# A change to a kernel

A Trainium2 kernel in raw Bass. Each change is traced through the code before it is run; then its result is given, and at the end why.

## The inputs

From the reference program:

~~~python
kernel_name = 'mk_gnn_preln_d1_gnn_r32_a978c8'
~~~

The reference program's inputs, by name, type and shape:

~~~text
x: float32 [3125, 64]
src: int32 [100000]
dst: int32 [100000]
edge_attr_64: float32 [100000, 64]
L0_gnn_enc_node_w: float32 [64, 64]
L0_gnn_enc_node_b: float32 [64]
L0_gnn_enc_edge_w: float32 [64, 64]
L0_gnn_enc_edge_b: float32 [64]
L0_gnn_ln_g: float32 [4, 64]
L0_gnn_ln_b: float32 [4, 64]
L0_gnn_mlp1_w: float32 [4, 64, 128]
L0_gnn_mlp1_b: float32 [4, 128]
L0_gnn_mlp_ln_g: float32 [4, 128]
L0_gnn_mlp_ln_b: float32 [4, 128]
L0_gnn_mlp2_w: float32 [4, 128, 64]
L0_gnn_mlp2_b: float32 [4, 64]
L0_gnn_t: float32 [4]
~~~

## The kernel

This version passes the check below. Parts that the changes do not touch are left out, as marked.

~~~python
import concourse.bass as bass
from concourse import mybir
from contextlib import ExitStack
F32 = mybir.dt.float32
BF16 = mybir.dt.bfloat16
I32 = mybir.dt.int32
U32 = mybir.dt.uint32
ALU = mybir.AluOpType
ACT = mybir.ActivationFunctionType
AX = mybir.AxisListType
N, H, E, L = 3125, 64, 100000, 4
H2 = 2 * H
MSG_EPS, DEN_EPS, LN_EPS = 1e-07, 1e-16, 1e-05
ROUND = 12582912.0
FAR = -1.0e30
P = 128
SUB = 4
CH = P * SUB
NCH = 98
HALF = NCH * CH
HALF_AT = E - HALF
assert HALF_AT <= HALF and NCH % 2 == 0 and HALF_AT % SUB == 0
CUT_COL = (HALF_AT - 1) - (NCH - 1) * CH
assert 0 <= CUT_COL < CH
NP, NK = 125, 25
assert NP * NK == N
WIDTHS = (3, 4, 4, 4, 4, 4, 2)
GW = max(WIDTHS)
GROUPS = [(sum(WIDTHS[:j]), w) for j, w in enumerate(WIDTHS)]
assert sum(WIDTHS) == NK
NG = len(GROUPS)
ECOLS = E // NP
HB = 10
NHB = ECOLS // HB
assert NHB % 2 == 0 and NHB * HB == ECOLS and NHB <= NCH - 4
SB = 500
NSB = E // SB
assert NSB * SB == E
EMPTY_ROW = 2 * HALF
PRE = 2
RING = 4
USES = [len(range(b, NCH, RING)) for b in range(RING)]
NPAIR = NCH // 2
PRING = 7
PUSES = NPAIR // PRING
assert PUSES * PRING == NPAIR
PAHEAD = PRING - 1
M_STORES = ((NPAIR + 1) // 2, NPAIR // 2)
HOT_AT = 2
assert HOT_AT + NHB + 5 < NCH
def program(nc, x, src, dst, attr, enc_w, enc_b, edge_w, edge_b, ln_g, ln_b, w1, b1, g1, bb1, w2, b2, t, out):
    ctx = ExitStack()
    with ctx:
        ctx.enter_context(nc.allow_non_contiguous_dma(reason="columns of parameters"))
        def sb(name, shape, dt=F32):
            return ctx.enter_context(nc.sbuf_tensor(name, shape, dt))
        def pb(name, shape, dt=F32):
            return ctx.enter_context(nc.psum_tensor(name, shape, dt))
        def sem(name):
            return ctx.enter_context(nc.semaphore(name))
        z_rows = nc.dram_tensor("z_rows", (N, H), F32, kind="Internal").ap()
        sw_rows = nc.dram_tensor("sw_rows", (2 * HALF + 1, 2 * H), F32, kind="Internal").ap()
        max_cols = nc.dram_tensor("max_cols", (H, HALF), F32, kind="Internal").ap()
        attr_cols = nc.dram_tensor("attr_cols", (NPAIR, P, 2 * CH), F32, kind="Internal").ap()
        rank_of = nc.dram_tensor("rank_of", (E,), I32, kind="Internal").ap()
        src_sorted = nc.dram_tensor("src_sorted", (E, 1), I32, kind="Internal").ap()
        dst_sorted = nc.dram_tensor("dst_sorted", (E, 1), I32, kind="Internal").ap()
        attr_sorted = nc.dram_tensor("attr_sorted", (E, H), F32, kind="Internal").ap()
# ... lines 69 to 79 left out
        b2_all = sb("b2_all", [NP, L, H])
# ... lines 81 to 96 left out
        def two(name, shape, dt=F32):
            return [sb(f"{name}{s}", shape, dt) for s in range(2)]
        attr_in = two("attr_in", [P, SUB, 2, H])
        attr_pair = [sb(f"attr_pair{b}", [P, 2 * CH]) for b in range(PRING)]
# ... lines 101 to 104 left out
        M = two("M", [P, 2 * CH + 1])
        S = two("S", [P, CH])
        W = two("W", [P, CH])
# ... lines 108 to 121 left out
        z = sb("z", [NP, NK, H])
        hres = sb("hres", [NP, NK, H])
        x_in = sb("x_in", [NP, NK, H])
        agg = two("agg", [NP, GW, H])
# ... lines 126 to 129 left out
        y_hat = two("y_hat", [NP, GW, H2])
        hid_t = two("hid_t", [H2, GW * NP])
        sq2, sum2, sd2 = two("sq2_", [NP, GW, H]), two("sum2_", [NP, GW]), two("sd2_", [NP, GW])
        rs2 = two("rs2_", [NP, GW])
        w1_mean = sb("w1_mean", [H + 1, L])
        w2_mean = sb("w2_mean", [H2, L])
        b2_mean = sb("b2_mean", [NP, L])
        eps_col = sb("eps_col", [P, 1])
        dst_win = sb("dst_win", [NCH, 2, CH + 1], I32)
        fall_sb = sb("fall_sb", [NCH, 2, CH], BF16)
        dst_cols = sb("dst_cols", [NP, ECOLS], I32)
        dst_f = sb("dst_f", [NP, ECOLS])
        hi_f = sb("hi_f", [NP, ECOLS])
        hi_b = sb("hi_b", [NP, ECOLS], BF16)
        lo_b = sb("lo_b", [NP, ECOLS], BF16)
        count_i = sb("count_i", [NP, NP], I32)
        count_b = sb("count_b", [NP, NP], BF16)
        hot_hi = two("hot_hi", [NP, HB, NP], BF16)
        hot_lo = two("hot_lo", [NP, HB, NK], BF16)
        hist = sb("hist", [NP, NK])
        hist_sum = sb("hist_sum", [NP, 1])
        cum = sb("cum", [NP, NK])
        scr = sb("scr", [NP, NK])
        scr2 = sb("scr2", [NP, NK])
        quad = sb("quad", [NP, NK])
        seam_j = sb("seam_j", [1, 4])
        kept_max = sb("kept_max", [P, NCH])
# ... lines 157 to 175 left out
        rank_row = sb("rank_row", [1, SB], I32)
        rank_cols = sb("rank_cols", [NP, ECOLS], I32)
        src_cols = sb("src_cols", [NP, ECOLS], I32)
        move_attr = sb("move_attr", [NP, H])
        move_rank = sb("move_rank", [NP, 1], I32)
# ... lines 181 to 187 left out
        pA = pb("pA", [P, CH])
        pH = pb("pH", [P, CH])
        pX = [pb(f"pX{s}", [P, CH]) for s in range(2)]
        pR = [pb(f"pR{s}", [P, CH]) for s in range(2)]
        pT = [pb(f"pT{s}", [P, CH]) for s in range(2)]
        def messages_bank(c, first_layer):
            return pX[c % 2] if first_layer else (pX + [pA])[c % 3]
        def falls_bank(c, first_layer):
            return pR[c % 2] if first_layer else (pR + [pH])[c % 3]
        par_in = sem("par_in")
        dst_in = sem("dst_in")
        x_loaded = sem("x_loaded")
        consts = sem("consts")
        dve_consts = sem("dve_consts")
        fall_ready, zero_stored = sem("fall_ready"), sem("zero_stored")
        src_in, src_f_ready, idx_tp, idx_ready = (sem(n) for n in ("src_in", "src_f_ready", "idx_tp", "idx_ready"))
        hot_ready, hot_used, hist_done, cum_step, cum_mm = (sem(n) for n in ("hot_ready", "hot_used", "hist_done", "cum_step", "cum_mm"))
        seam_known, seam_k_known, rows_known = sem("seam_known"), sem("seam_k_known"), sem("rows_known")
        order_step, order_tp, order_known = sem("order_step"), sem("order_tp"), sem("order_known")
        block_in, block_seen, rank_summed, rank_mm, rank_ready, rank_stored, rank_base, rank_base_mm = (
            sem(n) for n in ("block_in", "block_seen", "rank_summed", "rank_mm", "rank_ready", "rank_stored", "rank_base", "rank_base_mm"))
        cols_in, move_in, move_ready, moved, move_free, resorted_in = (
            sem(n) for n in ("cols_in", "move_in", "move_ready", "moved", "move_free", "resorted_in"))
        enc_in, enc_tp, enc_sb, enc_mm, enc_out = (sem(n) for n in ("enc_in", "enc_tp", "enc_sb", "enc_mm", "enc_out"))
        z_linear, z_ready, z_stored = sem("z_linear"), sem("z_ready"), sem("z_stored")
        layer_par = sem("layer_par")
        attr_loaded = [sem(f"attr_loaded{s}") for s in range(2)]
        cols_loaded = [sem(f"cols_loaded{b}") for b in range(PRING)]
        cols_stored = [sem(f"cols_stored{b}") for b in range(PRING)]
# ... lines 217 to 245 left out
        hid_done = sem("hid_done")
        o_mm = sem("o_mm")
        hres_done = sem("hres_done")
        sd2_done = sem("sd2_done")
        sum1_done, sum2_done = sem("sum1_done"), sem("sum2_done")
        out_ready, out_stored = sem("out_ready"), sem("out_stored")
        sp_passed, pool_passed, pe_passed, act_passed = (sem(f"{n}_passed") for n in ("sp", "pool", "pe", "act"))
        N_PAR = 2 + 9 + 4 + 2
        def done(turn):
            return turn + (1 + PRE)
        def value(engine, v):
            return v if isinstance(v, int) else engine.snap(v)
        def attr_t(c):
            return attr_pair[(c // 2) % PRING][:, (c % 2) * CH:(c % 2 + 1) * CH]
        def edge_rows(ap, h, first):
            return ap[bass.ds(first, CH), :].rearrange("(p t) c -> p t c", t=SUB)
        block = ctx.enter_context(nc.Block())
        @block.sync
        def _(sp):
            sp.dma_start(x_in[:, :, :], x.rearrange("(p k) c -> p k c", k=NK)).then_inc(x_loaded, 16)
            def load_windows(table, signal):
                for h in range(2):
                    first = h * HALF_AT
                    sp.dma_start(dst_win[:, h, 1:], table[first:first + HALF].rearrange("(q j) -> q j", j=CH)).then_inc(signal, 16)
                    tail = table[first:first + HALF - CH].rearrange("(q j) -> q j", j=CH)
                    sp.dma_start(dst_win[1:NCH, h, 0:1], tail[:, CH - 1:CH]).then_inc(signal, 16)
                sp.dma_start(seam_dst[:, :], table[HALF_AT - 1:HALF_AT + 1][None, :].to_broadcast([H, 2])).then_inc(signal, 16)
            def load_src(table, signal):
                for h in range(2):
                    sp.dma_start(src_win[:, h, :], table[h * HALF_AT:h * HALF_AT + HALF].rearrange("(q j) -> q j", j=CH)).then_inc(signal, 16)
            load_windows(dst, dst_in)
            load_src(src, src_in)
            sp.dma_start(dst_cols[:, :], dst.rearrange("(p c) -> p c", c=ECOLS)).then_inc(cols_in, 16)
            sp.wait_ge(order_known, 1)
            unsorted = sp.value_load(unsorted_i[0:1, 0:1], min_val=0, max_val=1)
            with sp.If(unsorted != 0):
                sp.sem_inc(rank_stored, 16)
                for sweep in range(2):
                    with sp.Fori(0, NSB) as b:
                        turn = sp.snap(b + sweep * NSB)
                        sp.wait_ge(block_seen, turn + 1)
                        sp.sem_inc(sp_passed, 1)
                        sp.dma_start(dst_all[:, :], dst[bass.ds(b * SB, SB)][None, :].to_broadcast([NP, SB])).then_inc(block_in, 16)
                        if sweep:
                            sp.wait_ge(rank_ready, b + 1)
                            sp.sem_inc(sp_passed, 1)
                            sp.dma_start(rank_of[bass.ds(b * SB, SB)][None, :], rank_row[:, :]).then_inc(rank_stored, 16)
                sp.wait_ge(rank_stored, 16 * (NSB + 1))
                sp.dma_start(rank_cols[:, :], rank_of.rearrange("(p c) -> p c", c=ECOLS)).then_inc(cols_in, 16)
                sp.dma_start(src_cols[:, :], src.rearrange("(p c) -> p c", c=ECOLS)).then_inc(cols_in, 16)
                with sp.Fori(0, ECOLS) as c:
                    sp.wait_ge(move_free, c + 1)
                    sp.sem_inc(sp_passed, 1)
                    sp.dma_start(move_attr[:, :], attr.rearrange("(p c) h -> p c h", c=ECOLS)[:, bass.ds(c, 1), :].rearrange("p o h -> p (o h)")).then_inc(move_in, 16)
                sp.wait_ge(move_free, ECOLS + 1)
                sp.wait_ge(src_in, 32)
                load_windows(dst_sorted.rearrange("e o -> (e o)"), resorted_in)
# ... lines 303 to 306 left out
            def load_attr(table, c):
                for h in range(2):
                    sp.dma_start(attr_in[c % 2][:, :, h, :], edge_rows(table, h, h * HALF_AT + c * CH)).then_inc(attr_loaded[c % 2], 16)
            def load_cols(q):
                sp.dma_start(attr_pair[q % PRING][:, :], attr_cols[q, :, :]).then_inc(cols_loaded[q % PRING], 16)
            def store_m(g0, q):
                sp.wait_ge(m_done, done(g0 + 2 * q + 1))
                sp.dma_start(max_cols[:, 2 * q * CH:2 * (q + 1) * CH], M[q % 2][H:P, 1:2 * CH + 1]).then_inc(m_stored[q % 2], 16)
            def store_sw(g0, c):
                sp.wait_ge(back_sb, 2 * g0 + 2 * (c + 1 + PRE))
                sp.dma_start(sw_rows[2 * c * CH:2 * (c + 1) * CH, :].rearrange("(p e) c -> p (e c)", e=2 * SUB),
                             sw_out[c % 2][:, :, :, :, :].rearrange("p h t s c -> p (h t s c)")).then_inc(sw_stored[c % 2], 16)
# ... lines 319 to 337 left out
            def store_z(j):
                k0, w = GROUPS[j]
                sp.dma_start(z_rows.rearrange("(p k) c -> p k c", k=NK)[:, k0:k0 + w, :], z[:, k0:k0 + w, :]).then_inc(z_stored, 16)
# ... lines 341 to 348 left out
            def next_layer(g0):
                for c in range(NCH):
                    if c % 2 == 0:
                        sp.wait_ge(x_mm, done(g0 + (c - 1)))
                        load_cols((c // 2 + PAHEAD) % NPAIR)
                    if c >= 2:
                        store_sw(g0, c - 2)
# ... lines 356 to 452 left out
        def _(act):
            for h in range(2):
                rows = slice(h * H, h * H + H)
                act.dma_start(edge_b2[rows, :], edge_b[:, None]).then_inc(par_in, 16)
            act.dma_start(t_all[:, :], t[None, :].to_broadcast([P, L])).then_inc(par_in, 16)
            act.dma_start(enc_wb[0:H, :], enc_w).then_inc(par_in, 16)
            act.dma_start(enc_wb[H:H + 1, :], enc_b[None, :]).then_inc(par_in, 16)
# ... lines 460 to 464 left out
            for all_, dram in ((lng_all, ln_g), (lnb_all, ln_b)):
                act.dma_start(all_[:, 0:L - 1, :], dram[None, 1:L, :].to_broadcast([NP, L - 1, H])).then_inc(par_in, 16)
                act.dma_start(all_[:, L - 1:L, :], dram[None, 0:1, :].to_broadcast([NP, 1, H])).then_inc(par_in, 16)
            act.dma_start(b2_all[:, :, :], b2[None, :, :].to_broadcast([NP, L, H])).then_inc(par_in, 16)
            act.wait_ge(dve_consts, 1)
            for h in range(2):
                rows = slice(h * H, h * H + H)
                act.dma_start(edge_w2[rows, rows], edge_w).then_inc(par_in, 16)
            act.wait_ge(enc_in, 1)
            act.activation(scr2[:, :], scr[:, :], ACT.Sqrt, bias=eps_col[0:NP, :]).then_inc(enc_in, 1)
            for j, (k0, w) in enumerate(GROUPS):
                act.wait_ge(enc_tp, j + 1)
                if j >= 2:
                    act.wait_ge(enc_mm, j - 1)
                act.activation(node_t[j % 2][0:H, 0:w * NP], (pA, pH)[j % 2][0:H, 0:w * NP], ACT.Copy).then_inc(enc_sb, 1)
            act.sem_inc(r_done, PRE)
            act.sem_inc(u_done, PRE)
# ... lines 482 to 489 left out
            def layer(l, first_layer=False):
                act.wait_ge(layer_par, l + 1)
                g0, q0 = value(act, l * NCH), value(act, l * (NCH // 2))
                def attr_to_sb(c):
                    act.wait_ge(attr_tp, done(c))
                    q = c // 2
                    if q >= PRING and c % 2 == 0:
                        act.wait_ge(cols_stored[q % PRING], 16 * (q // PRING))
                        act.wait_ge(x_mm, done(2 * (q - PRING) + 1))
                    act.activation(attr_t(c), pA[:, :], ACT.Copy).then_inc(attr_sb, 1)
                def messages(c):
                    s = c % 2
                    act.wait_ge(x_mm, done(g0 + c))
                    act.wait_ge(rex_done, done(g0 + (c - 2)))
                    act.activation(r[s][:, :], messages_bank(c, first_layer)[:, :], ACT.Relu, bias=edge_b2[:, :]).then_inc(r_done, 1)
                    act.wait_ge(r_done, done(g0 + c))
                    act.activation(u[s][:, :], r[s][:, :], ACT.Copy, scale=t_now[:, 0:1]).then_inc(u_done, 1)
                    act.activation(messages_bank(c, first_layer)[:, :], r[s][:, :], ACT.Copy, scale=t_now[:, 0:1]).then_inc(u_ps_done, 1)
                def exps(c):
                    act.wait_ge(dm_done, done(g0 + c))
                    act.activation(decay[c % 2][:, :], falls_bank(c, first_layer)[:, :], ACT.Exp).then_inc(decay_done, 1)
                    act.wait_ge(um_done, done(g0 + c))
                    act.activation(messages_bank(c, first_layer)[:, :], messages_bank(c, first_layer)[:, :], ACT.Exp).then_inc(ex_done, 1)
                def copy_out(c):
                    act.wait_ge(sw_stored[c % 2], q0 * 16 + (c // 2 + 1) * 16)
                    act.wait_ge(back_tp, done(g0 + c))
                    for b in range(2):
                        act.activation(sw_out[c % 2][:, :, 2 * b:2 * b + 2, :, :].rearrange("p h t s c -> p (t s) h c"),
                                       pT[b][:, :].rearrange("p (a h c) -> p a h c", a=4, h=2), ACT.Copy).then_inc(back_sb, 1)
                if first_layer:
                    attr_to_sb(0)
                for c in range(NCH):
                    messages(c)
                    if first_layer and c + 1 < NCH:
                        attr_to_sb(c + 1)
                    if c >= 1:
                        copy_out(c - 1)
                    exps(c)
                copy_out(NCH - 1)
                act.wait_ge(seam_max, l + 1)
                act.activation(seam_e[:, :], seam_m[:, :], ACT.Exp).then_inc(seam_exp, 1)
                act.activation(set_sqrt[:, :], eps_col[0:1, :], ACT.Sqrt)
                G0 = value(act, l * NG)
                def to_sb(j):
                    act.wait_ge(node_tp, done(G0 + j))
                    act.wait_ge(y_mm, done(G0 + (j - 2)))
                    w = GROUPS[j][1]
                    act.activation(node_t[j % 2][0:H, 0:w * NP], (pA, pH)[j % 2][0:H, 0:w * NP], ACT.Copy).then_inc(node_t_sb, 1)
                def deviation1(j):
                    act.wait_ge(y_mm, done(G0 + j))
                    w = GROUPS[j][1]
                    for k in range(w):
                        last = act.activation(sq1[j % 2][:, k, :], pX[j % 2][0:NP, k * H2:(k + 1) * H2], ACT.Square,
                                              accum_out=sum1[j % 2][:, k:k + 1])
                    last.then_inc(sum1_done, 1)
                    act.wait_ge(sum1_done, G0 + (j + 1))
                    act.activation(sd1[j % 2][:, 0:w], sum1[j % 2][:, 0:w], ACT.Sqrt, bias=eps_col[0:NP, :],
                                   scale=1.0 / H2).then_inc(sd1_done, 1)
                def deviation2(j):
                    act.wait_ge(hres_done, done(G0 + j))
                    k0, w = GROUPS[j]
                    for k in range(w):
                        last = act.activation(sq2[j % 2][:, k, :], hres[:, k0 + k, :], ACT.Square,
                                              accum_out=sum2[j % 2][:, k:k + 1])
                    last.then_inc(sum2_done, 1)
                    act.wait_ge(sum2_done, G0 + (j + 1))
                    act.activation(sd2[j % 2][:, 0:w], sum2[j % 2][:, 0:w], ACT.Sqrt, bias=eps_col[0:NP, :],
                                   scale=1.0 / H).then_inc(sd2_done, 1)
                def hidden(j):
                    act.wait_ge(hat_tp, done(G0 + j))
                    act.wait_ge(o_mm, done(G0 + (j - 2)))
                    w = GROUPS[j][1]
                    act.activation(hid_t[j % 2][:, 0:w * NP], pT[j % 2][:, 0:w * NP], ACT.Relu,
                                   bias=bb1_now[:, :], scale=g1_now[:, :]).then_inc(hid_done, 1)
                def relu_z(j):
                    act.wait_ge(z_linear, G0 + (j + 1))
                    act.sem_inc(act_passed, 1)
                    k0, w = GROUPS[j]
                    act.activation(z[:, k0:k0 + w, :], z[:, k0:k0 + w, :], ACT.Relu).then_inc(z_ready, 1)
# ... lines 569 to 587 left out
        def _(pe):
# ... lines 589 to 610 left out
            with pe.If(unsorted != 0):
                pe.wait_ge(rank_base, 1)
                pe.matmul(pH[0:NP, 0:1], below[:, :], row_count[:, :], start=True, stop=True).then_inc(rank_base_mm, 1)
                with pe.Fori(0, NSB) as b:
                    pe.wait_ge(rank_summed, b + 1)
# ... lines 616 to 628 left out
            def layer(l, first_layer=False):
# ... lines 630 to 638 left out
                def attr_to_channels(c):
                    pe.wait_ge(attr_loaded[c % 2], 32 * (c // 2 + 1))
                    if c >= 1:
                        pe.wait_ge(attr_sb, c)
                    for t4 in range(SUB):
                        last = pe.transpose(pA[:, t4:CH:SUB], attr_in[c % 2][:, t4, :, :].rearrange("p h c -> p (h c)"), ident[:, :])
                    last.then_inc(attr_tp, 1)
                def falls(c):
                    pe.wait_ge(decay_done, done(g0 + (c - banks)))
                    for h in range(2):
                        pe.matmul(falls_bank(c, first_layer)[h * H:(h + 1) * H, :], chunk_sel[:, c:c + 1].to_broadcast([NCH, H]), fall_sb[:, h, :],
                                  start=True, stop=True)
                def add_edges(c):
                    if first_layer:
                        pe.wait_ge(attr_sb, c + 1)
                    else:
                        pe.wait_ge(cols_loaded[(c // 2) % PRING], value(pe, (l - 1) * (16 * PUSES)) + 16 * (c // 2 // PRING + 1))
                    pe.wait_ge(sw_done, done(g0 + (c - banks)))
                    pe.matmul(messages_bank(c, first_layer)[:, :], edge_w2[:, :], attr_t(c), start=True, stop=False, skip_group_check=True)
                def add_nodes(c):
                    pe.wait_ge(gathered[c % RING], value(pe, l * (128 * USES[c % RING])) + 128 * (c // RING + 1))
                    for t4 in range(SUB):
                        last = pe.matmul(messages_bank(c, first_layer)[:, t4:CH:SUB], zsrc[c % RING][:, t4, :, :].rearrange("p h c -> p (h c)"), ident[:, :],
                                         start=False, stop=(t4 == SUB - 1), skip_group_check=True)
                    last.then_inc(x_mm, 1)
                def back(c):
                    pe.wait_ge(sw_done, done(g0 + c))
                    for b in range(2):
                        pe.wait_ge(back_sb, 2 * g0 + 2 * c + (2 * PRE + b - 1))
                        for t4 in range(2 * b, 2 * b + 2):
                            for n, scanned in enumerate((S, W)):
                                at = ((t4 % 2) * 2 + n) * P
                                last = pe.transpose(pT[b][:, at:at + P], scanned[c % 2][:, t4:CH:SUB], ident[:, :])
                    last.then_inc(back_tp, 1)
                hist_mm = dict(skip_group_check=True)
                def count_nodes(n):
                    pe.wait_ge(hot_ready, n + 1)
                    for col in range(HB):
                        last = pe.matmul(pH[0:NP, 0:NK], hot_hi[n % 2][:, col, :], hot_lo[n % 2][:, col, :],
                                         start=False, stop=False, **hist_mm)
                    last.then_inc(hot_used, 1)
                if first_layer:
                    attr_to_channels(0)
                    pe.matmul(pH[0:NP, 0:NK], zeros_b[:, :], zeros_b[:, 0:NK], start=True, stop=False, **hist_mm)
                falls(0)
                add_edges(0)
                if first_layer:
                    for c in range(NCH):
                        add_nodes(c)
                        if c + 1 < NCH:
                            attr_to_channels(c + 1)
                        if c >= 1:
                            back(c - 1)
                        if 0 <= c - 1 - HOT_AT < NHB:
                            count_nodes(c - 1 - HOT_AT)
                        if c - 1 - HOT_AT == NHB:
                            pe.matmul(pH[0:NP, 0:NK], zeros_b[:, :], zeros_b[:, 0:NK], start=False, stop=True,
                                      **hist_mm).then_inc(hist_done, 1)
                        if c - 1 - HOT_AT == NHB + 1:
                            pe.wait_ge(cum_step, 1)
                            pe.matmul(pH[0:NP, 64:65], below[:, :], hist_sum[:, :], start=True, stop=True).then_inc(cum_mm, 1)
                        if c - 1 - HOT_AT == NHB + 2:
                            pe.wait_ge(cum_step, 2)
                            pe.matmul(pH[0:NP, 128:128 + NP], seam_col[:, 0:1].to_broadcast([NP, NP]), ident[0:NP, 0:NP],
                                      start=True, stop=True).then_inc(cum_mm, 1)
                        if c - 1 - HOT_AT == NHB + 3:
                            pe.wait_ge(cum_step, 3)
                            pe.transpose(pH[0:1, 256:256 + NP], seam_kp[:, :], ident[0:NP, 0:NP]).then_inc(cum_mm, 1)
                        if c + 1 < NCH:
                            falls(c + 1)
# ... lines 709 to 725 left out
                pe.sem_inc(pe_passed, 1)
                pe.matmul(pT[0][0:NP, 0:H], seam_agg[:, 2:3].to_broadcast([H, NP]), ident[0:H, 0:H], start=True, stop=True).then_inc(seam_tp, 1)
                G0 = value(pe, l * NG)
                def to_channels(j):
                    k0, w = GROUPS[j]
                    pe.wait_ge(agg_done, done(G0 + j))
                    pe.wait_ge(node_t_sb, done(G0 + (j - 2)))
                    pe.sem_inc(pe_passed, 1)
                    for k in range(w):
                        last = pe.transpose((pA, pH)[j % 2][0:H, k * NP:(k + 1) * NP], agg[j % 2][:, k, :], ident[0:NP, 0:NP])
                    last.then_inc(node_tp, 1)
                def linear1(j):
                    k0, w = GROUPS[j]
                    pe.wait_ge(node_t_sb, done(G0 + j))
                    pe.wait_ge(y_hat_done, done(G0 + (j - 2)))
                    for k in range(w):
                        last = pe.matmul(pX[j % 2][0:NP, k * H2:(k + 1) * H2], node_t[j % 2][:, k * NP:(k + 1) * NP],
                                         w1_now[:, :], start=True, stop=True)
                    last.then_inc(y_mm, 1)
                def hat_to_channels(j):
                    k0, w = GROUPS[j]
                    pe.wait_ge(y_hat_done, done(G0 + j))
                    if j >= 2:
                        pe.wait_ge(hid_done, done(G0 + (j - 2)))
                    for k in range(w):
                        last = pe.transpose(pT[j % 2][:, k * NP:(k + 1) * NP], y_hat[j % 2][:, k, :], ident[0:NP, 0:NP])
                    last.then_inc(hat_tp, 1)
                def linear2(j):
                    k0, w = GROUPS[j]
                    pe.wait_ge(hid_done, done(G0 + j))
                    pe.wait_ge(hres_done, done(G0 + (j - 2)))
                    for k in range(w):
                        at = pR[j % 2][0:NP, k * H:(k + 1) * H]
                        last = pe.matmul(at, hid_t[j % 2][:, k * NP:(k + 1) * NP], w2_now[:, :], start=True, stop=True)
                    last.then_inc(o_mm, 1)
# ... lines 761 to 774 left out
        def _(dve):
# ... lines 776 to 825 left out
            with dve.If(unsorted != 0):
# ... lines 827 to 831 left out
                with dve.Fori(0, NSB) as b:
# ... lines 833 to 835 left out
                    for k in range(NK):
                        v.tensor_scalar(is_node[:, :], dst_all_f[:, :], node_f[:, k:k + 1], None, ALU.is_equal)
                        dve.drain()
                        v.tensor_reduce(block_count[:, k:k + 1], is_node[:, :], AX.X, ALU.add)
# ... lines 840 to 848 left out
                dve.wait_ge(rank_base_mm, 1)
                v.tensor_scalar(next_rank[:, :], block_count[:, :], pH[0:NP, 0:1], None, ALU.add)
                dve.drain()
                with dve.Fori(0, NSB) as b:
# ... lines 853 to 856 left out
                    for k in range(NK):
                        v.tensor_scalar(is_node[:, :], dst_all_f[:, :], node_f[:, k:k + 1], None, ALU.is_equal)
                        dve.drain()
                        v.tensor_tensor_scan(nth[:, :], is_node[:, :], no_add[:, :], next_rank[:, k:k + 1], ALU.add, ALU.add)
                        dve.drain()
                        v.tensor_copy(next_rank[:, k:k + 1], nth[:, SB - 1:SB])
                        v.tensor_tensor(is_node[:, :], is_node[:, :], nth[:, :], ALU.mult)
                        dve.drain()
                        v.tensor_tensor(rank_part[:, :], rank_part[:, :], is_node[:, :], ALU.add)
# ... lines 866 to 870 left out
                dve.wait_ge(cols_in, 48)
                with dve.Fori(0, ECOLS) as c:
                    dve.wait_ge(move_free, c + 1)
                    for to, table in ((move_rank, rank_cols), (move_src, src_cols), (move_dst, dst_cols)):
# ... lines 875 to 881 left out
            for h in range(2):
                v.tensor_tensor(dst_d[:, h, :], dst_win[:, h, 1:], dst_win[:, h, 0:CH], ALU.not_equal)
            dve.drain()
            for h in range(2):
                dve.wait_ge(idx_tp, h + 1)
                v.tensor_copy(idx_all[:, h, :, :], pR[h][:, 0:SUB * NCH].rearrange("p (t q) -> p t q", q=NCH)).then_inc(idx_ready, 1)
            v.tensor_scalar(fall_sb[:, :, :], dst_d[:, :, :], FAR, None, ALU.mult).then_inc(fall_ready, 1)
            v.tensor_tensor(seam_fall[:, :], seam_dst[:, 0:1], seam_dst[:, 1:2], ALU.not_equal)
            dve.drain()
            v.tensor_scalar(seam_fall[:, :], seam_fall[:, :], FAR, None, ALU.mult)
            v.tensor_copy(dst_f[:, :], dst_cols[:, :])
            dve.drain()
            v.tensor_scalar(hi_f[:, :], dst_f[:, :], 1.0 / NK, -(NK // 2) / NK, ALU.mult, ALU.add)
            dve.drain()
            v.tensor_scalar(hi_f[:, :], hi_f[:, :], ROUND, None, ALU.add)
            dve.drain()
            v.tensor_scalar(hi_f[:, :], hi_f[:, :], -ROUND, None, ALU.add)
            dve.drain()
            v.tensor_copy(hi_b[:, :], hi_f[:, :])
            v.scalar_tensor_tensor(out=lo_b[:, :], in0=hi_f[:, :], scalar=-float(NK), in1=dst_f[:, :], op0=ALU.mult, op1=ALU.add)
            dve.drain()
            dve.wait_ge(par_in, 16 * N_PAR)
            for counter in (m_done, d_done, dm_done, um_done, s_done, rex_done, sw_done, agg_done, y_hat_done, hres_done):
                dve.sem_inc(counter, PRE)
            for mean, weight, n in ((w1_mean, w1b, H2), (w2_mean, w2_all, H), (b2_mean, b2_all, H)):
                v.tensor_reduce(mean[:, :], weight[:, :, :], AX.X, ALU.add)
                dve.drain()
                v.tensor_scalar(mean[:, :], mean[:, :], 1.0 / n, None, ALU.mult)
                dve.drain()
                v.tensor_tensor(weight[:, :, :], weight[:, :, :], mean[:, :, None].to_broadcast(list(weight.shape)), ALU.subtract)
            dve.drain()
            def layer(l, seam_k_at=None, seam_cols=None):
                first_layer = seam_k_at is None
                one = bass.ds(l, 1)
                v.tensor_copy(t_now[:, :], t_all[:, one])
                v.tensor_copy(w1_now[:, :], w1b[:, one, :].rearrange("p o n -> p (o n)"))
                v.tensor_copy(w2_now[:, :], w2_all[:, one, :].rearrange("p o n -> p (o n)"))
                v.tensor_copy(g1_now[:, :], g1_all[:, one])
                v.tensor_copy(bb1_now[:, :], bb1_all[:, one])
                v.tensor_copy(lng_now[:, :], lng_all[:, one, :].rearrange("p o n -> p (o n)"))
                v.tensor_copy(lnb_now[:, :], lnb_all[:, one, :].rearrange("p o n -> p (o n)"))
                dve.drain().then_inc(layer_par, 1)
                v.tensor_tensor(hres[:, :, :], hres[:, :, :], b2_all[:, one, :].to_broadcast([NP, NK, H]), ALU.add)
                g0, q0 = value(dve, l * NCH), value(dve, l * (NCH // 2))
                def running_max(c):
                    q, at = c // 2, (c % 2) * CH
                    falls, msg, m = falls_bank(c, first_layer), messages_bank(c, first_layer), M[q % 2]
                    if at == 0:
                        m_last = M[(q - 1) % 2][:, 2 * CH:2 * CH + 1]
                        v.tensor_copy(m[:, 0:1], m_last)
                        if first_layer:
                            dve.wait_ge(m_stored[q % 2], 16 * (q // 2 + 1))
                        elif q < 2:
                            dve.wait_ge(m_stored[q], 16 * (M_STORES[q] + 1))
                    else:
                        m_last = m[:, at:at + 1]
                    dve.wait_ge(u_done, done(g0 + c))
                    v.tensor_tensor_scan(m[:, at + 1:at + CH + 1], falls[:, :], u[c % 2][:, :], m_last, ALU.add, ALU.max).then_inc(m_done, 1)
                    dve.wait_ge(m_done, done(g0 + c))
                    v.tensor_tensor(falls[:, :], falls[:, :], m[:, at:at + CH], ALU.add).then_inc(d_done, 1)
                    if not first_layer:
                        v.tensor_copy(kept_max[:, c:c + 1], m[:, bass.ds(seam_cols[c % 2], 1)])
                    dve.wait_ge(d_done, done(g0 + c))
                    v.tensor_tensor(falls[:, :], falls[:, :], m[:, at + 1:at + CH + 1], ALU.subtract).then_inc(dm_done, 1)
                    dve.wait_ge(u_ps_done, done(g0 + c))
                    v.tensor_tensor(msg[:, :], msg[:, :], m[:, at + 1:at + CH + 1], ALU.subtract).then_inc(um_done, 1)
                def running_sums(c):
                    s, s1 = c % 2, (c - 1) % 2
                    msg = messages_bank(c, first_layer)
                    dve.wait_ge(decay_done, done(g0 + c))
                    dve.wait_ge(ex_done, done(g0 + c))
                    dve.wait_ge(sw_done, done(g0 + (c - 1)))
                    dve.wait_ge(back_tp, done(g0 + (c - 2)))
                    v.tensor_tensor_scan(S[s][:, :], decay[s][:, :], msg[:, :], S[s1][:, CH - 1:CH], ALU.mult, ALU.add).then_inc(s_done, 1)
                    dve.wait_ge(s_done, done(g0 + c))
                    v.tensor_tensor(msg[:, :], r[s][:, :], msg[:, :], ALU.mult).then_inc(rex_done, 1)
                    dve.wait_ge(rex_done, done(g0 + c))
                    v.tensor_tensor_scan(W[s][:, :], decay[s][:, :], msg[:, :], W[s1][:, CH - 1:CH], ALU.mult, ALU.add).then_inc(sw_done, 1)
                def node_one_hots(n):
                    if n >= 2:
                        dve.wait_ge(hot_used, n - 1)
                    cols = slice(n * HB, (n + 1) * HB)
                    v.tensor_tensor(hot_hi[n % 2][:, :, :], count_b[:, None, 0:NP].to_broadcast([NP, HB, NP]),
                                    hi_b[:, cols][:, :, None].to_broadcast([NP, HB, NP]), ALU.is_equal)
                    v.tensor_tensor(hot_lo[n % 2][:, :, :], count_b[:, None, 0:NK].to_broadcast([NP, HB, NK]),
                                    lo_b[:, cols][:, :, None].to_broadcast([NP, HB, NK]), ALU.is_equal).then_inc(hot_ready, 1)
                def node_ends_1():
                    dve.wait_ge(hist_done, 1)
                    v.tensor_copy(hist[:, :], pH[0:NP, 0:NK])
                    dve.drain()
                    v.tensor_reduce(hist_sum[:, :], hist[:, :], AX.X, ALU.add).then_inc(cum_step, 1)
                    v.memset(scr[:, :], 0.0)
                    dve.drain()
                    v.tensor_tensor_scan(cum[:, :], hist[:, :], scr[:, :], 0.0, ALU.add, ALU.add)
                    v.tensor_scalar(has_edges[:, :], hist[:, :], 0.0, None, ALU.is_gt)
                def node_ends_2():
                    dve.wait_ge(cum_mm, 1)
                    dve.drain()
                    v.tensor_scalar(cum[:, :], cum[:, :], pH[0:NP, 64:65], None, ALU.add)
                    dve.drain()
                    v.tensor_scalar(scr[:, :], cum[:, :], float(HALF_AT), 1e9, ALU.is_le, ALU.mult)
                    dve.drain()
                    v.tensor_tensor(scr[:, :], scr[:, :], cum[:, :], ALU.add)
                    dve.drain()
                    v.tensor_reduce(seam_col[:, :], scr[:, :], AX.X, ALU.min).then_inc(cum_step, 1)
                def whole(out_ap, in_ap, n):
                    v.tensor_scalar(out_ap, in_ap, 1.0 / n, -(n - 1) / (2 * n), ALU.mult, ALU.add)
                    dve.drain()
                    v.tensor_scalar(out_ap, out_ap, ROUND, None, ALU.add)
                    dve.drain()
                    v.tensor_scalar(out_ap, out_ap, -ROUND, float(n), ALU.add, ALU.mult)
                    dve.drain()
                def node_ends_3():
                    dve.wait_ge(cum_mm, 2)
                    v.tensor_reduce(seam_f[:, :], pH[0:NP, 128:128 + NP], AX.X, ALU.min)
                    dve.drain()
                    v.tensor_scalar(seam_end[:, 0:1], seam_f[0:1, :], -float(1 + HALF_AT), None, ALU.add)
                    v.tensor_scalar(seam_j[:, 0:1], seam_f[0:1, :], -float(1 + HALF_AT), None, ALU.add)
                    dve.drain()
                    whole(seam_j[:, 1:2], seam_j[:, 0:1], SUB)
                    whole(seam_j[:, 2:3], seam_j[:, 0:1], CH)
                    v.tensor_scalar(seam_end[:, 2:3], seam_j[:, 2:3], 1.0 / CH, None, ALU.mult)
                    v.tensor_tensor(seam_end[:, 3:4], seam_j[:, 0:1], seam_j[:, 2:3], ALU.subtract)
                    v.scalar_tensor_tensor(out=seam_end[:, 1:2], in0=seam_j[:, 1:2], scalar=float(SUB), in1=seam_j[:, 0:1],
                                           op0=ALU.add, op1=ALU.add).then_inc(seam_known, 1)
                    v.tensor_scalar(seam_hot[:, :], cum[:, :], seam_f[:, 0:1], None, ALU.is_equal)
                    dve.drain()
                    v.tensor_tensor(seam_hot[:, :], seam_hot[:, :], has_edges[:, :], ALU.mult)
                    dve.drain()
                    v.tensor_reduce(seam_p[:, :], seam_hot[:, :], AX.X, ALU.max)
                    v.tensor_tensor(has_edges[:, :], has_edges[:, :], seam_hot[:, :], ALU.subtract)
                    v.tensor_tensor(seam_hot[:, :], seam_hot[:, :], count_b[:, 0:NK], ALU.mult)
                    dve.drain()
                    v.tensor_reduce(seam_kp[:, :], seam_hot[:, :], AX.X, ALU.max).then_inc(cum_step, 1)
                    v.tensor_scalar(scr2[:, :], cum[:, :], -1.0, 0.0, ALU.add, ALU.max)
                    dve.drain()
                    v.tensor_scalar(scr[:, :], scr2[:, :], float(HALF_AT), float(SUB - 2 * HALF_AT), ALU.is_ge, ALU.mult)
                    whole(quad[:, :], scr2[:, :], SUB)
                    v.tensor_tensor(scr[:, :], scr[:, :], scr2[:, :], ALU.add)
                    dve.drain()
                    v.tensor_tensor(scr[:, :], scr[:, :], quad[:, :], ALU.add)
                    dve.drain()
                    v.tensor_scalar(scr[:, :], scr[:, :], -float(EMPTY_ROW), None, ALU.add)
                    dve.drain()
                    v.tensor_tensor(scr[:, :], scr[:, :], has_edges[:, :], ALU.mult)
                    dve.drain()
                    v.tensor_scalar(scr[:, :], scr[:, :], float(EMPTY_ROW), None, ALU.add)
                    dve.drain()
                    v.tensor_copy(row_idx[0:NP, :], scr[:, :]).then_inc(rows_known, 1)
                def node_ends_4():
                    dve.wait_ge(cum_mm, 3)
                    v.tensor_reduce(seam_k[:, :], pH[0:1, 256:256 + NP], AX.X, ALU.max).then_inc(seam_k_known, 1)
                for c in range(NCH):
                    running_max(c)
                    if first_layer and 0 <= c - HOT_AT < NHB:
                        node_one_hots(c - HOT_AT)
                    running_sums(c)
                    if first_layer and c - HOT_AT == NHB + 1:
                        node_ends_1()
                    if first_layer and c - HOT_AT == NHB + 2:
                        node_ends_2()
                    if first_layer and c - HOT_AT == NHB + 3:
                        node_ends_3()
                    if first_layer and c - HOT_AT == NHB + 4:
                        node_ends_4()
                if seam_k_at is None:
                    dve.wait_ge(seam_k_known, 1)
                    seam_k_at = dve.value_load(seam_k[0:1, 0:1], min_val=0, max_val=NK - 1)
                    seam_col_at = dve.value_load(seam_end[0:1, 3:4], min_val=0, max_val=CH - 1)
                    seam_cols = [value(dve, seam_col_at + 1), value(dve, seam_col_at + (CH + 1))]
                last_s = (NCH - 1) % 2
                dve.wait_ge(sw_done, g0 + (NCH + PRE))
                dve.wait_ge(seam_in, l * 32 + 32)
                v.tensor_tensor(seam_m[:, 0:1], M[(NPAIR - 1) % 2][0:H, CH + CUT_COL + 1:CH + CUT_COL + 2], seam_fall[:, :], ALU.add)
                dve.drain()
                v.tensor_tensor(seam_x[:, :], seam_m[:, 0:1], seam_m[:, 1:2], ALU.max)
                dve.drain()
                v.tensor_scalar(seam_m[:, :], seam_m[:, :], seam_x[:, :], None, ALU.subtract).then_inc(seam_max, 1)
                dve.wait_ge(seam_exp, l + 1)
                v.tensor_scalar(seam_sw1[:, :], seam_sw1[:, :], seam_e[:, 1:2], None, ALU.mult)
                dve.drain()
                for n, scanned in enumerate((S, W)):
                    v.scalar_tensor_tensor(out=seam_sw[:, n:n + 1], in0=scanned[last_s][0:H, CUT_COL:CUT_COL + 1],
                                           scalar=seam_e[:, 0:1], in1=seam_sw1[:, n:n + 1], op0=ALU.mult, op1=ALU.add)
                dve.drain()
                v.tensor_scalar(seam_agg[:, 0:1], seam_sw[:, 0:1], DEN_EPS, None, ALU.add)
                v.scalar_tensor_tensor(out=seam_agg[:, 1:2], in0=seam_sw[:, 0:1], scalar=MSG_EPS, in1=seam_sw[:, 1:2], op0=ALU.mult, op1=ALU.add)
                dve.drain()
                v.reciprocal(seam_agg[:, 0:1], seam_agg[:, 0:1])
                dve.drain()
                v.tensor_tensor(seam_agg[:, 2:3], seam_agg[:, 0:1], seam_agg[:, 1:2], ALU.mult).then_inc(seam_mean, 1)
                dve.wait_ge(seam_tp, l + 1)
                v.tensor_scalar(seam_add[:, :], pT[0][0:NP, 0:H], seam_p[:, 0:1], None, ALU.mult)
                dve.drain()
                z_seam = z[:, bass.ds(seam_k_at, 1), :].rearrange("p o c -> p (o c)")
# ... lines 1077 to 1079 left out
                def aggregate(j):
                    k0, w = GROUPS[j]
                    ks = slice(k0, k0 + w)
                    dve.wait_ge(node_in[j], l * (16 * w) + 16 * w)
                    dve.wait_ge(node_tp, done(G0 + (j - 2)))
                    a = agg[j % 2][:, 0:w, :]
                    v.reciprocal(rden[:, 0:w, :], node_sw[0:NP, ks, 0, :])
                    dve.drain()
                    v.tensor_tensor(a, node_sw[0:NP, ks, 1, :], rden[:, 0:w, :], ALU.mult)
                    dve.drain()
                    v.scalar_tensor_tensor(out=a, in0=a, scalar=MSG_EPS, in1=z[:, ks, :], op0=ALU.add, op1=ALU.add).then_inc(agg_done, 1)
                def norm1(j):
                    w = GROUPS[j][1]
                    dve.wait_ge(sd1_done, done(G0 + j))
                    dve.wait_ge(hat_tp, done(G0 + (j - 2)))
                    v.reciprocal(rs1[j % 2][:, 0:w], sd1[j % 2][:, 0:w])
                    dve.drain()
                    v.tensor_tensor(y_hat[j % 2][:, 0:w, :], pX[j % 2][0:NP, 0:w * H2].rearrange("p (k c) -> p k c", c=H2),
                                    rs1[j % 2][:, 0:w, None].to_broadcast([NP, w, H2]), ALU.mult).then_inc(y_hat_done, 1)
                def residual(j):
                    k0, w = GROUPS[j]
                    ks = slice(k0, k0 + w)
                    dve.wait_ge(o_mm, done(G0 + j))
                    v.tensor_tensor(hres[:, ks, :], pR[j % 2][0:NP, 0:w * H].rearrange("p (k c) -> p k c", c=H), hres[:, ks, :],
                                    ALU.add).then_inc(hres_done, 1)
                def norm2(j):
                    k0, w = GROUPS[j]
                    ks = slice(k0, k0 + w)
                    dve.wait_ge(sd2_done, done(G0 + j))
                    v.reciprocal(rs2[j % 2][:, 0:w], sd2[j % 2][:, 0:w])
                    dve.drain()
                    for k in range(w):
                        v.scalar_tensor_tensor(out=z[:, k0 + k, :], in0=hres[:, k0 + k, :], scalar=rs2[j % 2][:, k:k + 1],
                                               in1=lng_now[:, :], op0=ALU.mult, op1=ALU.mult)
                    dve.drain()
                    v.tensor_tensor(z[:, ks, :], z[:, ks, :], lnb_now[:, None, :].to_broadcast([NP, w, H]), ALU.add).then_inc(z_linear, 1)
                aggregate(0)
                aggregate(1)
# ... lines 1118 to 1138 left out
_INS = ['x', 'src', 'dst', 'edge_attr_64', 'L0_gnn_enc_node_w', 'L0_gnn_enc_node_b', 'L0_gnn_enc_edge_w', 'L0_gnn_enc_edge_b',
        'L0_gnn_ln_g', 'L0_gnn_ln_b', 'L0_gnn_mlp1_w', 'L0_gnn_mlp1_b', 'L0_gnn_mlp_ln_g', 'L0_gnn_mlp_ln_b',
        'L0_gnn_mlp2_w', 'L0_gnn_mlp2_b', 'L0_gnn_t']
def kernel(**inputs):
# ... lines 1143 to 1148 left out
    for name in _INS:
        a = _np.ascontiguousarray(inputs[name])
        arrays[f"in_{name}_dram"] = a
        args.append(nc.dram_tensor(f"in_{name}_dram", a.shape, _mybir.dt.from_np(a.dtype), kind="ExternalInput").ap())
    args.append(nc.dram_tensor("out_0_dram", (N, H), _mybir.dt.float32, kind="ExternalOutput").ap())
# ... lines 1154 to 1157 left out
~~~

## The check

Each version is built for the chip and then run in the instruction-level simulator with its race detector on. The run must end, and the outputs must be finite and agree with the reference within bounds. A version can fail by a data race, a semaphore race, a deadlock, NaN or inf, wrong values, a read of memory that it has not written, or a refusal by the build. The simulator fills memory that was never written with NaN and refuses most reads of bytes that still belong to an earlier tile.

## Change 1, to the kernel above

~~~diff
--- before.py
+++ after.py
@@ -139,9 +139,8 @@
         fall_sb = sb("fall_sb", [NCH, 2, CH], BF16)
         dst_cols = sb("dst_cols", [NP, ECOLS], I32)
         dst_f = sb("dst_f", [NP, ECOLS])
-        hi_f = sb("hi_f", [NP, ECOLS])
-        hi_b = sb("hi_b", [NP, ECOLS], BF16)
-        lo_b = sb("lo_b", [NP, ECOLS], BF16)
+        hi_lo = sb("hi_lo", [NP, 2, ECOLS])
+        hi_f = hi_lo[:, 0, :]
         count_i = sb("count_i", [NP, NP], I32)
         count_b = sb("count_b", [NP, NP], BF16)
         hot_hi = two("hot_hi", [NP, HB, NP], BF16)
@@ -201,7 +200,7 @@
         dve_consts = sem("dve_consts")
         fall_ready, zero_stored = sem("fall_ready"), sem("zero_stored")
         src_in, src_f_ready, idx_tp, idx_ready = (sem(n) for n in ("src_in", "src_f_ready", "idx_tp", "idx_ready"))
-        hot_ready, hot_used, hist_done, cum_step, cum_mm = (sem(n) for n in ("hot_ready", "hot_used", "hist_done", "cum_step", "cum_mm"))
+        hot_in, hot_ready, hot_used, hist_done, cum_step, cum_mm = (sem(n) for n in ("hot_in", "hot_ready", "hot_used", "hist_done", "cum_step", "cum_mm"))
         seam_known, seam_k_known, rows_known = sem("seam_known"), sem("seam_k_known"), sem("rows_known")
         order_step, order_tp, order_known = sem("order_step"), sem("order_tp"), sem("order_known")
         block_in, block_seen, rank_summed, rank_mm, rank_ready, rank_stored, rank_base, rank_base_mm = (
@@ -255,6 +254,8 @@
             return turn + (1 + PRE)
         def value(engine, v):
             return v if isinstance(v, int) else engine.snap(v)
+        def hot_at(n):
+            return 400 + (n % 2) * 2 * HB
         def attr_t(c):
             return attr_pair[(c // 2) % PRING][:, (c % 2) * CH:(c % 2 + 1) * CH]
         def edge_rows(ap, h, first):
@@ -516,10 +517,17 @@
                     for b in range(2):
                         act.activation(sw_out[c % 2][:, :, 2 * b:2 * b + 2, :, :].rearrange("p h t s c -> p (t s) h c"),
                                        pT[b][:, :].rearrange("p (a h c) -> p a h c", a=4, h=2), ACT.Copy).then_inc(back_sb, 1)
+                def hot_numbers(n):
+                    if n >= 1:
+                        act.wait_ge(hot_used, n)
+                    act.activation(pH[0:NP, hot_at(n):hot_at(n) + 2 * HB].rearrange("p (s c) -> p s c", s=2),
+                                   hi_lo[:, :, n * HB:(n + 1) * HB], ACT.Copy).then_inc(hot_in, 1)
                 if first_layer:
                     attr_to_sb(0)
                 for c in range(NCH):
                     messages(c)
+                    if first_layer and 0 <= c - HOT_AT < NHB:
+                        hot_numbers(c - HOT_AT)
                     if first_layer and c + 1 < NCH:
                         attr_to_sb(c + 1)
                     if c >= 1:
@@ -687,10 +695,10 @@
                         add_nodes(c)
                         if c + 1 < NCH:
                             attr_to_channels(c + 1)
+                        if 0 <= c - 1 - HOT_AT < NHB:
+                            count_nodes(c - 1 - HOT_AT)
                         if c >= 1:
                             back(c - 1)
-                        if 0 <= c - 1 - HOT_AT < NHB:
-                            count_nodes(c - 1 - HOT_AT)
                         if c - 1 - HOT_AT == NHB:
                             pe.matmul(pH[0:NP, 0:NK], zeros_b[:, :], zeros_b[:, 0:NK], start=False, stop=True,
                                       **hist_mm).then_inc(hist_done, 1)
@@ -891,14 +899,13 @@
             v.tensor_scalar(seam_fall[:, :], seam_fall[:, :], FAR, None, ALU.mult)
             v.tensor_copy(dst_f[:, :], dst_cols[:, :])
             dve.drain()
-            v.tensor_scalar(hi_f[:, :], dst_f[:, :], 1.0 / NK, -(NK // 2) / NK, ALU.mult, ALU.add)
-            dve.drain()
-            v.tensor_scalar(hi_f[:, :], hi_f[:, :], ROUND, None, ALU.add)
-            dve.drain()
-            v.tensor_scalar(hi_f[:, :], hi_f[:, :], -ROUND, None, ALU.add)
-            dve.drain()
-            v.tensor_copy(hi_b[:, :], hi_f[:, :])
-            v.scalar_tensor_tensor(out=lo_b[:, :], in0=hi_f[:, :], scalar=-float(NK), in1=dst_f[:, :], op0=ALU.mult, op1=ALU.add)
+            v.tensor_scalar(hi_f, dst_f[:, :], 1.0 / NK, -(NK // 2) / NK, ALU.mult, ALU.add)
+            dve.drain()
+            v.tensor_scalar(hi_f, hi_f, ROUND, None, ALU.add)
+            dve.drain()
+            v.tensor_scalar(hi_f, hi_f, -ROUND, None, ALU.add)
+            dve.drain()
+            v.scalar_tensor_tensor(out=hi_lo[:, 1, :], in0=hi_f, scalar=-float(NK), in1=dst_f[:, :], op0=ALU.mult, op1=ALU.add)
             dve.drain()
             dve.wait_ge(par_in, 16 * N_PAR)
             for counter in (m_done, d_done, dm_done, um_done, s_done, rex_done, sw_done, agg_done, y_hat_done, hres_done):
@@ -921,7 +928,6 @@
                 v.tensor_copy(lng_now[:, :], lng_all[:, one, :].rearrange("p o n -> p (o n)"))
                 v.tensor_copy(lnb_now[:, :], lnb_all[:, one, :].rearrange("p o n -> p (o n)"))
                 dve.drain().then_inc(layer_par, 1)
-                v.tensor_tensor(hres[:, :, :], hres[:, :, :], b2_all[:, one, :].to_broadcast([NP, NK, H]), ALU.add)
                 g0, q0 = value(dve, l * NCH), value(dve, l * (NCH // 2))
                 def running_max(c):
                     q, at = c // 2, (c % 2) * CH
@@ -960,11 +966,12 @@
                 def node_one_hots(n):
                     if n >= 2:
                         dve.wait_ge(hot_used, n - 1)
-                    cols = slice(n * HB, (n + 1) * HB)
-                    v.tensor_tensor(hot_hi[n % 2][:, :, :], count_b[:, None, 0:NP].to_broadcast([NP, HB, NP]),
-                                    hi_b[:, cols][:, :, None].to_broadcast([NP, HB, NP]), ALU.is_equal)
-                    v.tensor_tensor(hot_lo[n % 2][:, :, :], count_b[:, None, 0:NK].to_broadcast([NP, HB, NK]),
-                                    lo_b[:, cols][:, :, None].to_broadcast([NP, HB, NK]), ALU.is_equal).then_inc(hot_ready, 1)
+                    dve.wait_ge(hot_in, n + 1)
+                    hi, lo = pH[0:NP, hot_at(n):hot_at(n) + HB], pH[0:NP, hot_at(n) + HB:hot_at(n) + 2 * HB]
+                    v.tensor_tensor(hot_hi[n % 2][:, :, :], hi[:, :, None].to_broadcast([NP, HB, NP]),
+                                    count_b[:, None, 0:NP].to_broadcast([NP, HB, NP]), ALU.is_equal)
+                    v.tensor_tensor(hot_lo[n % 2][:, :, :], lo[:, :, None].to_broadcast([NP, HB, NK]),
+                                    count_b[:, None, 0:NK].to_broadcast([NP, HB, NK]), ALU.is_equal).then_inc(hot_ready, 1)
                 def node_ends_1():
                     dve.wait_ge(hist_done, 1)
                     v.tensor_copy(hist[:, :], pH[0:NP, 0:NK])
@@ -1049,6 +1056,7 @@
                     seam_k_at = dve.value_load(seam_k[0:1, 0:1], min_val=0, max_val=NK - 1)
                     seam_col_at = dve.value_load(seam_end[0:1, 3:4], min_val=0, max_val=CH - 1)
                     seam_cols = [value(dve, seam_col_at + 1), value(dve, seam_col_at + (CH + 1))]
+                v.tensor_tensor(hres[:, :, :], hres[:, :, :], b2_all[:, one, :].to_broadcast([NP, NK, H]), ALU.add)
                 last_s = (NCH - 1) % 2
                 dve.wait_ge(sw_done, g0 + (NCH + PRE))
                 dve.wait_ge(seam_in, l * 32 + 32)
~~~

### Trace

1. The hunks, in order.
 - `hi_f`, `hi_b` and `lo_b` give way to `hi_lo` [125, 2, 800] F32, with `hi_f` as its view at index 0.
 - A new semaphore `hot_in` is added.
 - A new helper `hot_at(n)` gives column 400 or 420.
 - ACT gains `hot_numbers(n)`, which copies SBUF `hi_lo` into bank `pH`, for chunks c = 2 to 81.
 - PE's `count_nodes` moves ahead of `back(c - 1)`.
 - The DVE preparation writes `hi_lo` directly, and the two BF16 copies are gone.
 - The `hres += b2` instruction moves from the start of `layer` to after the chunk loop.
 - `node_one_hots` waits on `hot_in` and takes its numbers from `pH`.

2. Storage. The old three buffers took 3200 + 1600 + 1600 = 6400 bytes per partition. `hi_lo` takes 2 * 800 * 4 = 6400 bytes. SBUF use does not grow. The PSUM columns for the numbers are 400 to 419 and 420 to 439, inside the 512 of the bank. The other `pH` columns in this phase are 0:25, 64, 128:253 and 256:381, so no bytes overlap.

3. Who writes `hi_lo` before ACT reads it? The three `tensor_scalar` instructions write row 0 with a drain between each, and `scalar_tensor_tensor(out=hi_lo[:, 1, :]` writes row 1, followed by `dve.drain()`. Layer 0 then issues `dve.drain().then_inc(layer_par, 1)`, and ACT's `layer` begins with `act.wait_ge(layer_par, l + 1)`. The first `hot_numbers` comes after that wait, and n = 79 reads columns 790:800, the last of the 800. Both halves are written in full.

4. Are the values the same? `hi` is 0 to 124 and `lo` is `dst - 25 * hi`, 0 to 24. Both are integers that F32 holds exactly, and `count_b` holds 0 to 124 exactly in BF16. DVE compares in FP32. The operand order is swapped, but `is_equal` is symmetric. The one-hot shapes stay [125, 10, 125] and [125, 10, 25].

5. Operand legality. The ACT output is PSUM F32 with 2 * 10 elements per partition, from an SBUF input of the same shape. That satisfies the 4-byte write rule in the Trainium skill's PSUM page. Each DVE instruction has one PSUM tensor input and one SBUF input, within the limit of one. GpSimd is not involved.

6. Can ACT's write in `pH` meet PE writing the same bank? The skill's PSUM page counts collisions by bank and quadrant, so disjoint columns do not help. For n = 0 (c = 2), ACT has passed `act.wait_ge(x_mm, done(g0 + c))`. PE issued the zero matmul on `pH` before `falls(0)` and `add_nodes(0)`, and matmuls complete in program order, so x_mm of chunk 2 covers it. PE's next touch of `pH` is `count_nodes(0)` behind `hot_ready` 1. DVE increments that after its wait for `hot_in` 1, which is incremented by ACT's write itself. That trip is ordered.

7. Middle trip, n = 40. ACT waits `hot_used` 40, the completion of `count_nodes(39)`, then writes columns 400:420 and raises `hot_in` to 41. DVE waits 41, reads both halves and raises `hot_ready` to 41 on the second compare. PE waits 41, issues ten matmuls and raises `hot_used` to 41 on the last. ACT's n = 41 waits 41. The bank passes ACT, DVE, PE in a strict ring, so no two engines use it together. The first compare finishes before the second on DVE's in-order stream.

8. Last trip, n = 79 (c = 81). PE counts it at c = 82, and the closing zero matmul with `hist_done` comes at c = 83. DVE's `node_ends_1` reads `pH` behind `hist_done`. ACT makes no further `hot_numbers`, so the later single-column matmuls see no ACT access.

9. Are any accumulated bits lost? The histogram's `start=True` matmul clears and sets the bits before the loop, and later ones use `start=False`. The skill's PSUM page says ACT and DVE accesses leave the bits alone. Columns 0:25 therefore keep their sum. The other matmuls with `start=True` in `pH` run after `hist_done` and after `hist` is copied (`cum_step` 1). The numbers are read while the histogram group is open. That page allows a synchronised read in a group, and `hist_mm` carries `skip_group_check=True`.

10. Is the hot buffer reuse intact? `node_one_hots(n)` keeps `hot_used >= n - 1` for n >= 2, so `count_nodes(n - 2)` is complete before slot n % 2 is overwritten. The `hot_in` wait is even stronger. The single-wait source is the same: only `count_nodes` increments `hot_used`, and only `hot_numbers` increments `hot_in`.

11. Can the new waits form a cycle? Take c = 10. ACT is in `hot_numbers(8)` and needs `hot_used` 8, which is `count_nodes(7)` in PE's trip c = 10. Before it PE needs `add_nodes(10)`, already implied by x_mm, and `attr_to_channels(11)`, which needs `attr_sb` 11. ACT made copies 0 to 10 by the end of trip 9, so the count is 11. `count_nodes(7)` then needs `hot_ready` 8, from DVE trip c = 9.

12. DVE trip 9 needs `u_done` for chunk 9 and `u_ps_done` from ACT's `messages(9)`, and `hot_in` 8 from `hot_numbers(7)`, all in ACT's trip 9. It also needs `running_sums(8)`, fed by `exps(8)` in trip 8 and `back_tp` for chunk 6. `falls(9)` was issued in PE trip 8. Nothing asks for ACT past `hot_numbers(8)`. With `count_nodes` ahead of `back(9)`, ACT does not wait for `sw_done` of chunk 9 either.

13. Does moving `count_nodes` starve `back(9)`? It needs `sw_done` for chunk 9, so DVE's sums and ACT's `exps(9)`. Its largest `back_sb` target is 18 + 4 = 22, met with PRE credit 4 by copies up to `copy_out(8)`, which ACT does in trip 9. The first trip, c = 3, needs `hot_ready` 1 from DVE trip 2 and closes alike. The sync engine's first-layer loop (first_layer, partly left out) is not printed. Its attribute load for c + 1 was already needed by ACT after `messages(c)`, and the `m_stored` target is for stores two pairs back.

14. The moved `hres` addition. Within the printed chunk loop nothing reads or writes `hres`, while `residual(j)` reads it much later. Between them lie several `dve.drain()` calls in the seam block, so the sum has landed. ACT's earlier `deviation2` reads are covered by `norm2`'s `sd2_done` wait, and ACT's next ones wait on `hres_done`. `one` is still the same index and `b2_all` is centred before the layers. The unprinted parts of end_layer and layer settle nothing further here.

15. Weighing. No certain fault emerged. The riskiest new access is ACT's write into `pH` beside the open histogram group, closed by `act.wait_ge(hot_used, n)` and, for n = 0, by the x_mm wait. The remaining doubts are the unprinted sync loop and the builder's treatment of a foreign write in an open group. The forecast is a pass.

Verdict before the run: it passes the check (chance of passing: 83 in 100).

### Result

The version passed the check. It also gave the right result on a Trainium2 chip.

## Why change 1 passed

A near version failed with a data race:

~~~text
PsumBankConflict: PSUM bank conflict (core 0): Activation WRITE(pH) and the earlier DVE READ(pH) both use PSUM bank 1, partitions 0-31, and nothing orders them: the earlier instruction is DVE instruction #158 and engine Activation is only synchronized with DVE instructions through #156.
Prior Instruction I-19354 : DVE TensorTensor out=[dt.bfloat16@hot_lo0_set:[[250, 125], [1, 250]]] in=[dt.float32@pH_set+410:[[512, 125], [1, 10], [0, 25]], dt.bfloat16@count_b_set:[[125, 125], [0, 10], [1, 25]]] op=AluOpType.is_equal  update:S[hot_ready]++1
[cut]
~~~

From that version to this one:

~~~diff
--- before.py
+++ after.py
@@ -519,6 +519,6 @@
                                        pT[b][:, :].rearrange("p (a h c) -> p a h c", a=4, h=2), ACT.Copy).then_inc(back_sb, 1)
                 def hot_numbers(n):
-                    if n >= 2:
-                        act.wait_ge(hot_ready, n - 1)
+                    if n >= 1:
+                        act.wait_ge(hot_used, n)
                     act.activation(pH[0:NP, hot_at(n):hot_at(n) + 2 * HB].rearrange("p (s c) -> p s c", s=2),
                                    hi_lo[:, :, n * HB:(n + 1) * HB], ACT.Copy).then_inc(hot_in, 1)
@@ -696,8 +696,8 @@
                         if c + 1 < NCH:
                             attr_to_channels(c + 1)
+                        if 0 <= c - 1 - HOT_AT < NHB:
+                            count_nodes(c - 1 - HOT_AT)
                         if c >= 1:
                             back(c - 1)
-                        if 0 <= c - 1 - HOT_AT < NHB:
-                            count_nodes(c - 1 - HOT_AT)
                         if c - 1 - HOT_AT == NHB:
                             pe.matmul(pH[0:NP, 0:NK], zeros_b[:, :], zeros_b[:, 0:NK], start=False, stop=True,
~~~

The delicate access is ACT's write of the next numbers into `pH`, a bank that DVE reads for the one-hots and PE writes for the histogram. The Trainium skill's PSUM page counts collisions by bank and quadrant, so disjoint columns (400:420 against 420:440, or 0:25) give no protection.

For n >= 1 the line that keeps it right is `act.wait_ge(hot_used, n)`. `hot_used` n is raised by the last matmul of `count_nodes(n - 1)`. That matmul waited for `hot_ready` n, which DVE raises on its second compare, after both reads of block n - 1. One wait therefore covers DVE and PE. For n = 0 the `x_mm` wait in `messages(2)` covers the zero matmul.

The near version waited only `hot_ready` n - 1, and only for n >= 2. That covers DVE's reads of block n - 2, which protects the two column halves but not the bank. Its message shows this: DVE's read at `pH_set+410` into `hot_lo0_set` is the low half of an even block, instruction #158, while ACT was synchronized only through #156. The pair is likely block 0's read and ACT's write of block 1, which had no hot wait at all. PE's `count_nodes` was not covered by the hot wait there either; no message names that pair.

The trace in hindsight. The forecast was right. Steps 6 and 7 decided it: they took bank and quadrant as the unit and traced ACT, DVE, PE round one bank.
Step 8 says "later single-column matmuls": the three later operations write 1, 125 and 125 columns.
Step 9 says "The other matmuls with `start=True` in `pH` run after `hist_done`": the `rank_base_mm` matmul into `pH[0:NP, 0:1]` is issued earlier, under `pe.If`, before the histogram. Neither changes the conclusion.
The run settles step 15's doubts for this version: the unprinted sync loop did not stall, and the build took ACT's write during the open group. Steps 13 and 14 leaned partly on left-out lines.

To carry over. When an engine starts writing scratch numbers into a PSUM bank that others use, check that its wait covers every other engine's last access to the whole bank and quadrant, not only to the columns being reused. A wait one block back that suffices for double-buffered columns is too weak for the bank.
